# A change to a kernel

A Trainium2 kernel in Tile for eight cores. Each change is traced through the code before it is run; then its result is given, and at the end why.

## The inputs

From the reference program:

~~~python
kernel_name = 'mk_xattn_seq_d1_seqx_r8_24beea'
~~~

The reference program's inputs, by name, type and shape, before any split over the cores:

~~~text
x: bfloat16 [4, 256, 160]
ctx_2048: bfloat16 [4, 1601, 256]
fside_S_0: bfloat16 [256]
L0_xattn_W_q: bfloat16 [160, 160]
L0_xattn_W_k: bfloat16 [256, 160]
L0_xattn_W_v: bfloat16 [256, 160]
L0_xattn_W_k_ip: bfloat16 [256, 160]
L0_xattn_W_v_ip: bfloat16 [256, 160]
L0_xattn_W_out: bfloat16 [160, 160]
L0_xattn_b_out: bfloat16 [160]
~~~

## The kernel

This version passes the check below.

~~~python
import numpy as np
import concourse.bass as bass
import concourse.tile as tile
from concourse import mybir
from concourse.libnrt import PhysicalAddress, get_dma_mask_from_physical, logical_to_physical_core_id
BF = mybir.dt.bfloat16
F32 = mybir.dt.float32
AF = mybir.ActivationFunctionType
OP = mybir.AluOpType
AX = mybir.AxisListType
NG, NJ = 5, 3
NQ = 3
W = 280
UW = 269
SCALE = 8.0 ** -0.5
LN_SCALE = float(2.0 ** 20)
LIMIT = 60.0
def input_shard_spec():
    b = ("core_a", "core_b")
    return {"x": (b, None, None), "ctx_2048": (b, None, None),
            "L0_xattn_W_q": (None, "hbm"), "L0_xattn_W_k": (None, "hbm"), "L0_xattn_W_v": (None, "hbm"),
            "L0_xattn_W_k_ip": (None, "hbm"), "L0_xattn_W_v_ip": (None, "hbm"), "L0_xattn_W_out": ("hbm", None)}
def kernel(tc, ins, outs):
    nc = tc.nc
    out = outs[0]
    x, ctx, fs = ins["x"], ins["ctx_2048"], ins["fside_S_0"]
    wq, wk, wv = ins["L0_xattn_W_q"], ins["L0_xattn_W_k"], ins["L0_xattn_W_v"]
    wki, wvi = ins["L0_xattn_W_k_ip"], ins["L0_xattn_W_v_ip"]
    wo, bo = ins["L0_xattn_W_out"], ins["L0_xattn_b_out"]
    from contextlib import ExitStack
    with ExitStack() as es:
        sb = es.enter_context(tc.tile_pool(name="sb", bufs=1))
        wk_pool = es.enter_context(tc.tile_pool(name="wkp", bufs=2))
        ps = es.enter_context(tc.tile_pool(name="ps", bufs=1, space=bass.MemoryType.PSUM))
        vcopy, acopy, pcopy = nc.vector.tensor_copy, nc.scalar.copy, nc.gpsimd.tensor_copy
        def bank(shape, dt=F32, name="bk", tag="ub"):
            return ps.tile(shape, dt, name=name, tag=tag, bufs=2)
        EC = [sb.tile([128, 12, W], BF, name=f"EC{c}") for c in range(2)]
        main = ctx[0, 0:1536, :].rearrange("(p c) e -> p c e", c=12)
        eye = sb.tile([128, 128], BF, name="eye")
        m16 = sb.tile([128, 4, 4], F32, name="m16")
        maskt = sb.tile([128, 4], F32, name="maskt")
        MK = sb.tile([128, 4, 128], BF, name="MK")
        xt = sb.tile([128, 2, 160], BF, name="xt")
        WQ = sb.tile([80, 176], BF, name="WQ")
        WK = sb.tile([128, 176], BF, name="WK")
        WVI = sb.tile([128, 2, 84], BF, name="WVI")
        WKI = sb.tile([128, 176], BF, name="WKI")
        WVP = sb.tile([128, 2, 80], BF, name="WVP")
        WOT = sb.tile([80, 160], BF, name="WOT")
        WW = sb.tile([120, 160], BF, name="WW")
        m80 = sb.tile([80, 10], F32, name="m80")
        eyeh = sb.tile([128, 128], BF, name="eyeh")
        fsb = sb.tile([128, 2], BF, name="fsb")
        bob = sb.tile([1, 160], BF, name="bob")
        tl = sb.tile([65, 256], BF, name="tl")
        ET5 = sb.tile([128, 5, W], BF, name="ET5")
        warm = sb.tile([128, 512], BF, name="warm")
        ones = sb.tile([128, 128], BF, name="ones")
        one1 = sb.tile([1, 64], BF, name="one1")
        ET_ = mybir.EngineType
        order = es.enter_context(ExitStack())
        order.enter_context(tc.manual_schedule(engines={ET_.PE, ET_.Activation, ET_.DVE, ET_.Pool}))
        nc.scalar.preload_act_table_set("natural_log_exp_and_others")
        nc.vector.memset(warm[:], 0.0)
        nc.vector.memset(eye[:], 1.0)
        nc.vector.memset(m16[:], 1.0)
        nc.gpsimd.affine_select(eye[:], eye[:], [[-1, 128]], OP.is_equal, 0.0, base=0, channel_multiplier=1)
        nc.gpsimd.affine_select(m16[:], m16[:], [[-8, 4], [-32, 4]], OP.is_ge, 0.0, base=0, channel_multiplier=1)
        nc.gpsimd.affine_select(m16[:], m16[:], [[8, 4], [32, 4]], OP.is_ge, 0.0, base=7, channel_multiplier=-1)
        nc.vector.tensor_reduce(maskt[:], m16[:], AX.X, OP.add)
        vcopy(MK[:], maskt[:].unsqueeze(2).to_broadcast([128, 4, 128]))
        nc.sync.dma_start(out=EC[0][:, 0:4, 8:264], in_=main[:, 0:4, :])
        def rows(ap, k):
            return ap.rearrange("(i b k) c -> k i b c", b=2, k=2)[k]
        x0 = x[0, :, :]
        nc.scalar.dma_start(out=xt[0:64], in_=rows(x0, 0))
        nc.gpsimd.dma_start(out=tl[:], in_=ctx[0, 1536:1601, :])
        nc.sync.dma_start(out=xt[64:128], in_=rows(x0, 1))
        nc.scalar.dma_start(out=WK[:, 0:160], in_=wk[:, :].rearrange("(p a) c -> p (a c)", a=2))
        nc.sync.dma_start(out=WQ[:, 0:160], in_=wq[:, :].rearrange("(p a) c -> p (a c)", a=2))
        nc.sync.dma_start(out=EC[0][:, 4:8, 8:264], in_=main[:, 4:8, :])
        nc.scalar.dma_start(out=WVI[:, :, 0:80], in_=wv[:, :].rearrange("(p a) c -> p a c", a=2))
        nc.sync.dma_start(out=EC[0][:, 8:12, 8:264], in_=main[:, 8:12, :])
        for j in range(2):
            nc.sync.dma_start(out=ET5[64 * j:64 * j + 64, :, 8:264],
                              in_=ctx[0, 1536:1600, :].unsqueeze(1).to_broadcast([64, 5, 256]))
        nc.sync.dma_start(out=EC[1][:, :, 8:264], in_=main[:, :, :])
        for k in range(2):
            nc.sync.dma_start(out=fsb[64 * k:64 * k + 64], in_=fs[:].rearrange("(i b k) -> k i b", b=2, k=2)[k])
        nc.sync.dma_start(out=bob[:], in_=bo[:].rearrange("(a c) -> a c", a=1))
        nc.sync.dma_start(out=WKI[:, 0:160], in_=wki[:, :].rearrange("(p a) c -> p (a c)", a=2))
        nc.sync.dma_start(out=WVP[:], in_=wvi[:, :].rearrange("(p a) c -> p a c", a=2))
        nc.sync.dma_start(out=WOT[:], in_=wo[:, :])
        nc.sync.dma_start(out=WW[40:120, :], in_=wo[:, :])
        nc.vector.memset(WQ[:, 160:176], 0.0)
        nc.vector.memset(WK[:, 160:176], 0.0)
        nc.gpsimd.memset(WKI[:, 160:176], 0.0)
        for c in range(2):
            nc.gpsimd.memset(EC[c][:, :, 264:265], 1.0)
        nc.gpsimd.memset(ET5[:, :, 264:265], 1.0)
        nc.gpsimd.memset(ones[:], 4.0)
        nc.gpsimd.memset(one1[:], 0.5)
        nc.gpsimd.memset(m80[:], 1.0)
        nc.gpsimd.affine_select(m80[:], m80[:], [[-8, 10]], OP.is_ge, 0.0, base=0, channel_multiplier=1)
        nc.gpsimd.affine_select(m80[:], m80[:], [[8, 10]], OP.is_ge, 0.0, base=7, channel_multiplier=-1)
        nc.gpsimd.tensor_scalar(eyeh[:], eye[:], 0.5, None, OP.mult)
        lnb = sb.tile([128, 2], F32, name="lnb")
        nc.gpsimd.memset(lnb[:, 0:1], 1e-30)
        nc.gpsimd.memset(lnb[:, 1:2], float(0.5 * np.log(LN_SCALE)))
        def rsqrt(ap):
            nc.scalar.activation(ap, ap, AF.Ln, scale=LN_SCALE, bias=lnb[:, 0:1])
            nc.scalar.activation(ap, ap, AF.Exp, scale=-0.5, bias=lnb[:, 1:2])
        wps = bank([128, 512], F32, "wps", "ua")
        def warmup(k, n):
            for _ in range(k):
                nc.tensor.matmul(wps[:, 0:n], warm[:, 0:128], warm[:, 0:n], start=True, stop=True)
        xT = sb.tile([80, 2, 256], BF, name="xT")
        QR = sb.tile([128, NQ, 256], BF, name="QR")
        QB = [sb.tile([128, 4, 128], BF, name=f"QB_{g}") for g in range(NG)]
        ETs = [sb.tile([128, 2, 4, 128], BF, name=f"ET_{s}") for s in range(NJ)]
        KG = sb.tile([128, NQ, NJ, 128], BF, name="KG")
        VT = sb.tile([128, 12, 84], BF, name="VT")
        def qquads(lo, hi, q_ps):
            for q in range(lo, hi):
                for a in range(2):
                    for r in range(4):
                        nc.tensor.matmul(q_ps[32 * r:32 * r + 32, q - lo, :], WQ[:, 80 * a + 32 * q:80 * a + 32 * q + 32],
                                         xT[:, a, :], start=(a == 0), stop=(a == 1), tile_position=(0, 32 * r),
                                         skip_group_check=True)
            return lambda: vcopy(QR[:, lo:hi, :], q_ps)
        def qmask(g):
            q, m = g // 2, 2 * (g % 2)
            nc.vector.tensor_tensor(QB[g][:].rearrange("p (b j) s -> p b j s", b=2),
                                    QR[:, q, :].rearrange("p (b s) -> p b s", b=2).unsqueeze(2).to_broadcast([128, 2, 2, 128]),
                                    MK[:, m:m + 2].unsqueeze(1).to_broadcast([128, 2, 2, 128]), OP.mult)
        def transposes(s, tps, engs, halves=(0, 1)):
            for eh in halves:
                for c in range(4):
                    nc.tensor.transpose(tps[eh][:, c, :], EC[0][:, 4 * s + c, 8:264].rearrange("p (e a) -> p a e", a=2)[:, eh, :], eye[:])
            for eh in halves:
                if engs[eh]:
                    engs[eh](ETs[s][:, eh], tps[eh])
        def kproj(s, q0, q1, copy, tag):
            kp = bank([128, q1 - q0, 128], F32, "kp", tag)
            for q in range(q0, q1):
                for eh in range(2):
                    for r in range(4):
                        nc.tensor.matmul(kp[32 * r:32 * r + 32, q - q0, :], WK[:, 80 * eh + 32 * q:80 * eh + 32 * q + 32],
                                         ETs[s][:, eh, r, :], start=(eh == 0), stop=(eh == 1),
                                         tile_position=(0, 32 * r), skip_group_check=True)
            return lambda: copy(KG[:, q0:q1, s, :], kp[:])
        def slots(e, c0, c1):
            ap = EC[e][:, c0:c1, :]
            return bass.AP(tensor=ap.tensor, offset=ap.offset, ap=[ap.ap[0], [W, c1 - c0], [UW, 2], [1, 8]])
        def vproj(c0, tag):
            vp = bank([128, 2, 84], F32, "vp", tag)
            for i in range(2):
                c = c0 + i
                for eh in range(2):
                    nc.tensor.matmul(vp[:, i, :], ETs[c // 4][:, eh, c % 4, :], WVI[:, eh, :],
                                     start=(eh == 0), stop=(eh == 1))
            def evac():
                vcopy(VT[:, c0:c0 + 2, :], vp[:])
                fill_v(0, c0, c0 + 2)
                fill_ip(0, c0, c0 + 2)
            return evac
        def fill_v(g, c0=0, c1=12):
            pcopy(slots(g % 2, c0, c1), VT[:, c0:c1, 16 * g:16 * g + 16].rearrange("p c (k d) -> p c k d", k=2))
        def fill_ip(c, c0=0, c1=12):
            pcopy(EC[c][:, c0:c1, 265:269], VT[:, c0:c1, 80:84])
        PT, PTT, UB = {}, {}, {}
        def scores(g, s):
            sc = ps.tile([128, 4, 512], F32, name="sc", tag="sc", bufs=1)
            for r in range(4):
                nc.tensor.matmul(sc[:, r, :], KG[32 * r:32 * r + 32, g // 2, s, :],
                                 QB[g][32 * r:32 * r + 32].rearrange("p h s -> p (h s)"),
                                 start=True, stop=True, tile_position=(32 * r, 0))
            pt = wk_pool.tile([128, 4, 4, 128], BF, name="pt", tag="pt", bufs=7)
            nc.scalar.activation(pt[:].rearrange("p r h s -> p r (h s)"), sc[:], AF.Exp, scale=SCALE)
            PT[g, s] = pt
        def ubank(g, j):
            if (g, j) in UB:
                return UB[g, j], False
            UB[g, j] = bank([128, 512], F32, f"ub{j}", "ua" if j < 2 else "ub")
            return UB[g, j], True
        def umain(g, s, heads, stop=False):
            for j in heads:
                ub, first = ubank(g, j)
                e = EC[g % 2]
                o = 0 if j % 2 == 0 else 8
                for c in range(4):
                    nc.tensor.matmul(ub[:, 0:UW], PT[g, s][:, c, j, :], e[:, 4 * s + c, o:o + UW],
                                     start=(first and c == 0), stop=(stop and c == 3))
        def utail(g, heads, stops=()):
            first = {u: ubank(g, u)[1] for u in heads}
            for u in heads:
                j, bk = u % 2, u // 2
                nc.tensor.matmul(UB[g, u][:, 0:UW], PTT["t"][64 * j:64 * j + 61, g, 128 * bk:128 * bk + 128],
                                 ET5[64 * j:64 * j + 61, g, 8 * j:8 * j + UW],
                                 start=first[u], stop=u in stops, tile_position=(64 * j, 0))
        warmup(5, 512)
        tp0 = [bank([128, 4, 128], BF, "tp0")[:] for _ in range(2)]
        transposes(0, tp0, (vcopy, None), (0,))
        xT_ps = bank([80, 2, 2, 128], BF, "xT_ps", "ua")
        for a in range(2):
            for bk in range(2):
                nc.tensor.transpose(xT_ps[:, a, bk, :], xt[:, bk, :].rearrange("p (c a) -> p a c", a=2)[:, a, :], eye[:])
        acopy(xT[:].rearrange("p a (b s) -> p a b s", b=2), xT_ps[:])
        transposes(0, tp0, (None, vcopy), (1,))
        qquads(0, 1, bank([128, 1, 256], F32, "q0", "ua")[:])()
        kproj(0, 0, 1, acopy, "ub")()
        qmask(0)
        tt = bank([128, 2, 66], BF, "tt", "ua")
        for eh in range(2):
            nc.tensor.transpose(tt[:, eh, 0:65], tl[:].rearrange("p (e a) -> p a e", a=2)[:, eh, :], eye[0:65, 0:65])
        ETT = sb.tile([128, 2, 65], BF, name="ETT")
        vcopy(ETT[:], tt[:, :, 0:65])
        vcopy(WVI[:, :, 80:84], ETT[:, :, 61:65])
        tp1 = bank([128, 2, 4, 128], BF, "tp1")
        transposes(1, [tp1[:, 0], tp1[:, 1]], (vcopy, vcopy))
        scores(0, 0)
        ev = vproj(0, "ua"), vproj(2, "ua")
        ev[0]()
        kproj(1, 0, 1, vcopy, "ub")()
        ev[1]()
        tp2 = bank([128, 2, 4, 128], BF, "tp2")
        transposes(2, [tp2[:, 0], tp2[:, 1]], (vcopy, vcopy))
        qq = qquads(1, 3, bank([128, 2, 256], F32, "q_ps")[:])
        qq()
        scores(0, 1)
        umain(0, 0, (0, 1))
        kproj(2, 0, 1, vcopy, "ub")()
        qmask(1)
        ev = vproj(4, "ub"), vproj(6, "ub")
        ev[0](), ev[1]()
        scores(0, 2)
        KTS = sb.tile([128, NQ, 64], BF, name="KTS")
        KTB = sb.tile([128, NQ, 4, 64], BF, name="KTB")
        VTT = sb.tile([128, 80], BF, name="VTT")
        kt_ps = bank([128, NQ, 64], F32, "kt_ps")
        for q in range(NQ):
            for eh in range(2):
                for r in range(4):
                    nc.tensor.matmul(kt_ps[32 * r:32 * r + 32, q, :], WK[:, 80 * eh + 32 * q:80 * eh + 32 * q + 32],
                                     ETT[:, eh, 0:64], start=(eh == 0), stop=(eh == 1),
                                     tile_position=(0, 32 * r), skip_group_check=True)
        vcopy(KTS[:], kt_ps[:])
        nc.vector.tensor_tensor(KTB[:], KTS[:].unsqueeze(2).to_broadcast([128, NQ, 4, 64]),
                                MK[:, :, 0:64].unsqueeze(1).to_broadcast([128, NQ, 4, 64]), OP.mult)
        umain(0, 1, (0, 1))
        ev = vproj(8, "ub"), vproj(10, "ub")
        ev[0](), ev[1]()
        fill_ip(1)
        fill_v(1)
        scores(1, 0)
        vt_ps = bank([128, 84], F32, "vt_ps")
        for eh in range(2):
            for k in range(2):
                nc.tensor.matmul(vt_ps[64 * k:64 * k + 64, :], ETT[:, eh, 0:64], WVI[:, eh, :],
                                 start=(eh == 0), stop=(eh == 1), tile_position=(0, 64 * k), skip_group_check=True)
        vcopy(VTT[:], vt_ps[:, 0:80])
        vcopy(ET5[:, :, 265:269], vt_ps[:, 80:84].unsqueeze(1).to_broadcast([128, 5, 4]))
        for j in range(2):
            pcopy(ET5[:, :, 269 * j:269 * j + 8], VTT[:].rearrange("p (g q) -> p g q", g=5)[:, :, 8 * j:8 * j + 8])
        kproj(0, 1, 3, vcopy, "ub")()
        umain(0, 2, (0, 1))
        kproj(1, 1, 3, vcopy, "ub")()
        def tails():
            sc = ps.tile([128, 4, 512], F32, name="sc", tag="sc", bufs=1)
            for g in range(NG):
                r, m = g % 4, 2 * (g % 2)
                nc.tensor.matmul(sc[:, r, 256 * (g // 4):256 * (g // 4) + 256],
                                 KTB[32 * r:32 * r + 32, g // 2, m:m + 2].rearrange("p j t -> p (j t)"),
                                 QR[32 * r:32 * r + 32, g // 2, :],
                                 start=True, stop=True, tile_position=(32 * r, 0))
            ptt = sb.tile([128, NG, 256], BF, name="ptt")
            nc.scalar.activation(ptt[:, 0:4], sc[:, :, 0:256], AF.Exp, scale=SCALE)
            nc.scalar.activation(ptt[:, 4], sc[:, 0, 256:512], AF.Exp, scale=SCALE)
            PTT["t"] = ptt
        KB = sb.tile([32, NQ, 4, 4], BF, name="KB")
        VB = sb.tile([80, 10, 4], BF, name="VB")
        SIP = sb.tile([128, 2, 12, 4], F32, name="SIP")
        Y = sb.tile([128, 2, 120], BF, name="Y")
        ipn = sb.tile([128, 4], F32, name="ipn")
        sq = sb.tile([128, 2, 4], BF, name="sq")
        nc.gpsimd.tensor_tensor(sq[:], ETT[:, :, 61:65], ETT[:, :, 61:65], OP.mult)
        fsf = sb.tile([128, 2], F32, name="fsf")
        ipb = []
        def ip_setup1():
            b = bank([128, 512], F32, "ips")
            ipb.append(b)
            ki = b[0:32, 0:12].rearrange("p (u n) -> p u n", n=4)
            for q in range(NQ):
                for eh in range(2):
                    nc.tensor.matmul(ki[:, q, :], WKI[:, 80 * eh + 32 * q:80 * eh + 32 * q + 32], ETT[:, eh, 61:65],
                                     start=(eh == 0), stop=(eh == 1), skip_group_check=True)
            for eh in range(2):
                nc.tensor.matmul(b[0:80, 16:20], WVP[:, eh, :], ETT[:, eh, 61:65],
                                 start=(eh == 0), stop=(eh == 1), skip_group_check=True)
            for eh in range(2):
                nc.tensor.matmul(b[:, 48:52], ones[:], sq[:, eh, :], start=(eh == 0), stop=(eh == 1),
                                 skip_group_check=True)
            nc.vector.tensor_tensor(KB[:], ki.unsqueeze(2).to_broadcast([32, NQ, 4, 4]),
                                    maskt[0:32].unsqueeze(1).unsqueeze(3).to_broadcast([32, NQ, 4, 4]), OP.mult)
            nc.vector.tensor_tensor(VB[:], b[0:80, 16:20].unsqueeze(1).to_broadcast([80, 10, 4]),
                                    m80[:].unsqueeze(2).to_broadcast([80, 10, 4]), OP.mult)
            nc.vector.tensor_scalar(ipn[:], b[:, 48:52], 4e-24, None, OP.max)
            vcopy(fsf[:], fsb[:])
        def ip_setup2():
            (b,) = ipb
            sip = b[:, 64:160]
            for bk in range(2):
                for q in range(NQ):
                    nc.tensor.matmul(sip[:, 48 * bk + 16 * q:48 * bk + 16 * q + 16], QR[0:32, q, 128 * bk:128 * bk + 128],
                                     KB[:, q].rearrange("p j n -> p (j n)"), start=True, stop=True, skip_group_check=True)
            nc.vector.tensor_scalar(SIP[:].rearrange("p b h n -> p (b h n)"), sip, SCALE, None, OP.mult)
        def vo_setup():
            b = bank([128, 512], F32, "vo")
            nc.tensor.matmul(b[0:40, 0:160], VB[:].rearrange("p h n -> p (h n)"), WOT[:], start=True, stop=True)
            vcopy(WW[0:40, :], b[0:40, 0:160])
        kmx = sb.tile([128, NQ], F32, name="kmx")
        ktm = sb.tile([128, NQ], F32, name="ktm")
        qmx = sb.tile([128, NQ], F32, name="qmx")
        zz = sb.tile([128, NQ, 16], BF, name="zz")
        flag = sb.tile([1, 1], mybir.dt.int32, name="flag")
        def kbound(q):
            nc.vector.tensor_reduce(kmx[:, q:q + 1], KG[:, q].rearrange("p s t -> p (s t)"), AX.X, OP.max,
                                    apply_absolute_value=True)
        def qbound():
            nc.vector.tensor_reduce(ktm[:], KTS[:], AX.X, OP.max, apply_absolute_value=True)
            nc.vector.tensor_reduce(qmx[:], QR[:], AX.X, OP.max, apply_absolute_value=True)
        def bound():
            nc.vector.tensor_tensor(kmx[:], kmx[:], ktm[:], OP.max)
            nc.vector.tensor_tensor(kmx[:], kmx[:], qmx[:], OP.mult)
            nc.vector.tensor_tensor(zz[:], kmx[:].unsqueeze(2).to_broadcast([128, NQ, 16]),
                                    m16[:].rearrange("p j r -> p (j r)").unsqueeze(1).to_broadcast([128, NQ, 16]), OP.mult)
        def bound2():
            bd = bank([1, 40], F32, "bd", "ub")
            nc.tensor.matmul(bd[:], ones[:, 0:1], zz[:].rearrange("p q n -> p (q n)")[:, 0:40], start=True, stop=True)
            bm = sb.tile([1, 1], F32, name="bm")
            nc.vector.tensor_reduce(bm[:], bd[:], AX.X, OP.max)
            nc.vector.tensor_scalar(flag[:], bm[:], 4.0 * LIMIT / SCALE, None, OP.is_gt)
        US = {}
        def ucopy(g, pr):
            if pr == 0:
                US[g] = wk_pool.tile([128, 2, 1064], F32, name="us", tag="us", bufs=2)
            for j in (2 * pr, 2 * pr + 1):
                b = (j % 2) * UW
                vcopy(US[g][:, pr, b:b + UW], UB[g, j][:, 0:UW])
        def phase(*gens):
            gens = list(gens)
            while gens:
                for z in list(gens):
                    if next(z, 1):
                        gens.remove(z)
        def finalize(g, by_act=()):
            us = US[g]
            mid = us[:, :, 264:264 + 522].rearrange("p a (b k) -> p a b k", k=261)
            zv = mid[:, :, :, 0]
            ipv = mid[:, :, :, 1:5]
            vv = us[:, :, 0:1060].rearrange("p a (b k) -> p a b k", k=530)[:, :, :, 0:8]
            rz = wk_pool.tile([128, 2, 2], F32, name="rz", tag="rz")
            nsq = wk_pool.tile([128, 2, 2], F32, name="nsq", tag="nsq")
            f = wk_pool.tile([128, 2, 2], F32, name="f", tag="f")
            fu = wk_pool.tile([128, 4, 4], F32, name="fu", tag="fu")
            mx = wk_pool.tile([128, 4], F32, name="mx", tag="mx")
            zi = wk_pool.tile([128, 4], F32, name="zi", tag="zi")
            f4 = fu[:].rearrange("p (a b) n -> p a b n", a=2)
            z4 = zi[:].rearrange("p (a b) -> p a b", a=2)
            nc.vector.reciprocal(rz[:], zv)
            yield 0
            for u in range(4):
                junk = wk_pool.tile([128, 256], BF, name="junk", tag="junk", bufs=4)
                e0 = 8 if u % 2 == 0 else UW
                a, b = u // 2, u % 2
                ev = us[:, a, e0:e0 + 256]
                if a in by_act:
                    nc.scalar.activation(junk[:], ev, AF.Square, scale=rz[:, a, b:b + 1], accum_out=f[:, a, b:b + 1])
                else:
                    nc.vector.scalar_tensor_tensor(junk[:], ev, rz[:, a, b:b + 1], ev, OP.mult, OP.mult,
                                                   accum_out=nsq[:, a, b:b + 1])
                    yield 0
            nc.vector.tensor_tensor(Y[:, :, 40 + 16 * g:56 + 16 * g].rearrange("p a (b d) -> p a b d", b=2), vv,
                                    rz[:].unsqueeze(3).to_broadcast([128, 2, 2, 8]), OP.mult)
            yield 0
            k = 2 - len(by_act)
            nc.vector.tensor_tensor(f[:, 0:k], nsq[:, 0:k], rz[:, 0:k], OP.mult)
            yield 0
            nc.vector.tensor_tensor(f4, ipv, ipn[:].unsqueeze(1).unsqueeze(1).to_broadcast([128, 2, 2, 4]), OP.mult)
            yield 1
            rsqrt(f[:])
            nc.vector.scalar_tensor_tensor(f[:], f[:], 1e12, rz[:], OP.min, OP.mult)
            yield 0
            nc.vector.tensor_tensor(f4, f4, f[:].unsqueeze(3).to_broadcast([128, 2, 2, 4]), OP.mult)
            yield 0
            nc.vector.tensor_tensor(f4, f4, SIP[:, :, 2 * g:2 * g + 2], OP.add)
            yield 0
            nc.vector.tensor_reduce(mx[:], fu[:], AX.X, OP.max)
            yield 0
            nc.vector.tensor_tensor(fu[:], fu[:], mx[:].unsqueeze(2).to_broadcast([128, 4, 4]), OP.subtract)
            yield 1
            nc.scalar.activation(fu[:], fu[:], AF.Exp)
            nc.vector.tensor_reduce(zi[:], fu[:], AX.X, OP.add)
            yield 0
            nc.vector.reciprocal(zi[:], zi[:])
            yield 0
            nc.vector.tensor_tensor(z4, z4, fsf[:].unsqueeze(2).to_broadcast([128, 2, 2]), OP.mult)
            yield 0
            nc.vector.tensor_tensor(Y[:, :, 8 * g:8 * g + 8].rearrange("p a (b n) -> p a b n", b=2), f4,
                                    z4.unsqueeze(3).to_broadcast([128, 2, 2, 4]), OP.mult)
            yield 1
        def small():
            return [wk_pool.tile([128, n], F32, name=nm, tag=nm, bufs=5) for nm, n in (("st", 8), ("wl", 4), ("ful", 4))]
        def finalize_last(g, u, tiles, ub=None, vs=None):
            st, w, fu = tiles
            bk, h = u // 2, 2 * g + u % 2
            nsq, rz, f, nm, zi = (st[:, i:i + 1] for i in range(5))
            if ub is None:
                ub = UB[g, u]
                e0, zc, vc = (8, 264, 0) if u % 2 == 0 else (0, 256, 261)
                vs = ub[:, vc:vc + 8]
            else:
                e0, zc = 0, 256
            junk = wk_pool.tile([128, 256], BF, name="junkl", tag="junkl", bufs=2)
            nc.vector.reciprocal(rz, ub[:, zc:zc + 1])
            nc.scalar.activation(junk[:], ub[:, e0:e0 + 256], AF.Square, scale=rz, accum_out=nsq)
            yield 0
            nc.vector.scalar_tensor_tensor(w[:], ub[:, zc + 1:zc + 5], rz, ipn[:], OP.mult, OP.mult)
            yield 0
            nc.vector.tensor_scalar(Y[:, bk, 40 + 8 * h:48 + 8 * h], vs, rz, None, OP.mult)
            rsqrt(nsq)
            yield 1
            nc.vector.tensor_scalar(f, nsq, 1e12, None, OP.min)
            yield 0
            nc.vector.scalar_tensor_tensor(fu[:], w[:], f, SIP[:, bk, h, :], OP.mult, OP.add)
            yield 0
            nc.vector.tensor_reduce(nm, fu[:], AX.X, OP.max, negate=True)
            nc.scalar.activation(fu[:], fu[:], AF.Exp, bias=nm, accum_out=zi)
            yield 1
            nc.vector.reciprocal(zi, zi)
            yield 0
            nc.vector.tensor_scalar(Y[:, bk, 4 * h:4 * h + 4], fu[:], zi, fsf[:, bk:bk + 1], OP.mult, OP.mult)
            yield 1
        A, B = (0, 1), (2, 3)
        every = [sb.tile([128, 2, 2, 320], BF, name=f"every{b}") for b in range(2)]
        total = [sb.tile([128, 2, 320], BF, name=f"total{b}") for b in range(2)]
        mine = [sb.tile([64, 2, 160], BF, name=f"mine{b}") for b in range(2)]
        tails()
        kproj(2, 1, 3, vcopy, "ub")()
        umain(0, 0, B)
        scores(1, 1)
        utail(0, A, A)
        umain(0, 1, B)
        umain(0, 2, B)
        ucopy(0, 0)
        qmask(2)
        scores(1, 2)
        utail(0, B, B)
        ucopy(0, 1)
        fill_v(2)
        for g in range(1, NG - 1):
            umain(g, 0, A)
            if g == 1:
                ip_setup1()
            if g == 2:
                vo_setup()
            if g == 3:
                bound2()
            scores(g + 1, 0)
            if g == 1:
                rsqrt(ipn[:])
            umain(g, 1, A)
            if g == 1:
                ip_setup2()
            fz = finalize(g - 1)
            phase(fz)
            if g + 2 < NG:
                qmask(g + 2)
            if g == 1:
                kbound(0)
                kbound(1)
            if g == 2:
                for e in every:
                    nc.gpsimd.memset(e[:], 0.0)
                kbound(2)
                qbound()
                bound()
            umain(g, 0, B)
            scores(g + 1, 1)
            utail(g, A + B)
            umain(g, 1, B)
            umain(g, 2, A, True)
            ucopy(g, 0)
            phase(fz)
            scores(g + 1, 2)
            umain(g, 2, B, True)
            ucopy(g, 1)
            if g + 2 < NG:
                fill_v(g + 2)
                phase(fz)
            else:
                old = fz
        g = NG - 1
        tiles = [small() for _ in range(4)]
        last = [finalize_last(g, u, tiles[u]) for u in range(4)]
        umain(g, 0, A)
        umain(g, 1, A)
        utail(g, A + B)
        umain(g, 2, A, True)
        for s in range(NJ):
            umain(g, s, (2,), s == 2)
        for s in range(NJ):
            umain(g, s, (3,), s == 2)
        fz = finalize(g - 1, (1,))
        phase(fz, old)
        phase(fz, last[0])
        phase(fz, last[1])
        phase(last[0])
        phase(last[1], last[0])
        phase(last[2], last[1])
        big = nc.values_load(flag[0:1, 0:1], min_val=0, max_val=1)
        with tc.If(big > 0, preferred_fallthrough_block=True):
            P = sb.tile([128, 4, 384], BF, name="P")
            Pt = sb.tile([128, 64], BF, name="Pt")
            PF = sb.tile([128, 13, 128], BF, name="PF")
            nc.vector.memset(Pt[:], 0.0)
            for i in range(20):
                g, u = i // 4, i % 4
                hd, q = 2 * g + u % 2, g // 2
                sc = ps.tile([128, 4, 512], F32, name="scf", tag="sc", bufs=1)
                for r in range(4):
                    qh = QB[g][32 * r:32 * r + 32, u, :]
                    t0 = 0 if r % 2 == 0 else 29
                    nc.tensor.matmul(sc[:, r, 0:384], qh, KG[32 * r:32 * r + 32, q].rearrange("p s t -> p (s t)"),
                                     start=True, stop=True, tile_position=(32 * r, 0))
                    nc.tensor.matmul(sc[:, r, 384:416], qh, KTS[32 * r:32 * r + 32, q, t0:t0 + 32],
                                     start=True, stop=True, tile_position=(32 * r, 0), skip_group_check=True)
                nm = wk_pool.tile([128, 1], F32, name="nmf", tag="nmf")
                nc.vector.tensor_reduce(nm[:], sc[:, :, 0:416], AX.XY, OP.max, negate=True)
                nc.vector.tensor_scalar(nm[:], nm[:], SCALE, None, OP.mult)
                nc.scalar.activation(P[:], sc[:, :, 0:384], AF.Exp, scale=SCALE, bias=nm[:])
                nc.scalar.activation(Pt[:, 0:32], sc[:, 0, 384:416], AF.Exp, scale=SCALE, bias=nm[:])
                nc.scalar.activation(Pt[:, 32:61], sc[:, 1, 387:416], AF.Exp, scale=SCALE, bias=nm[:])
                pp = ps.tile([128, 4, 1024], BF, name="pp", tag="sc", bufs=1)
                for c in range(12):
                    nc.tensor.transpose(pp[:, c // 4, 128 * (c % 4):128 * (c % 4) + 128],
                                        P[:, c % 4, 128 * (c // 4):128 * (c // 4) + 128], eye[:])
                nc.tensor.transpose(pp[0:64, 3, 0:128], Pt[:], eye[:])
                acopy(PF[:, 0:12, :].rearrange("p (b c) s -> p b (c s)", b=3), pp[:, 0:3, 0:512])
                acopy(PF[0:64, 12, :], pp[0:64, 3, 0:128])
                again = (g, u) == (NG - 1, 3)
                ue = UB[g, u] if again else bank([128, 512], F32, "ue", "ua")
                uv = None if again else bank([128, 512], F32, "uv", "ua")
                for c in range(13):
                    n = 128 if c < 12 else 61
                    lhs = PF[0:n, c, :]
                    if again:
                        re = EC[0][:, c, 8:8 + UW] if c < 12 else ET5[0:n, g, 8:8 + UW]
                        nc.tensor.matmul(ue[:, 0:UW], lhs, re, start=(c == 0), stop=(c == 12))
                        continue
                    re = EC[0][:, c, 8:269] if c < 12 else ET5[0:n, g, 8:269]
                    rv = VT[:, c, 8 * hd:8 * hd + 8] if c < 12 else VTT[0:n, 8 * hd:8 * hd + 8]
                    nc.tensor.matmul(ue[:, 0:261], lhs, re, start=(c == 0), stop=(c == 12))
                    nc.tensor.matmul(uv[:, 0:8], lhs, rv, start=(c == 0), stop=(c == 12))
                if again:
                    continue
                z = finalize_last(g, u, tiles[u] if g == NG - 1 else small(), ue, uv[:, 0:8])
                phase(z)
                if (g, u) != (NG - 1, 2):
                    phase(z)
                    phase(z)
        g = NG - 1
        fin = ps.tile([128, 4, 512], F32, name="fin", tag="sc", bufs=1)
        yT = sb.tile([120, 2, 128], BF, name="yT")
        yT_ps = [fin[0:120, 3 * bk, 0:64].bitcast(BF) for bk in range(2)]
        o_ps = [[fin[0:64, 1 + k, 0:160] for k in range(2)], [bank([64, 160], F32, f"o{k}", "ua")[:] for k in range(2)]]
        def base(bk):
            for k in range(2):
                nc.tensor.matmul(o_ps[bk][k], eyeh[:, 64 * k:64 * k + 64], xt[:, bk, :], start=True, stop=False)
                nc.tensor.matmul(o_ps[bk][k], one1[:], bob[:], start=False, stop=False)
        def project(bk):
            for k in range(2):
                nc.tensor.matmul(o_ps[bk][k], yT[:, bk, 64 * k:64 * k + 64], WW[:], start=False, stop=True)
        phase(last[3])
        phase(last[2])
        phase(last[3])
        phase(last[2])
        nc.tensor.transpose(yT_ps[0], Y[:, 0, :], eye[:])
        acopy(yT[:, 0, :], yT_ps[0])
        base(0)
        base(1)
        project(0)
        phase(last[3])
        nc.tensor.transpose(yT_ps[1], Y[:, 1, :], eye[:])
        vcopy(yT[:, 1, :], yT_ps[1])
        for k in range(2):
            acopy(mine[0][:, k, :], o_ps[0][k])
        project(1)
        for k in range(2):
            (vcopy, acopy)[k](mine[1][:, k, :], o_ps[1][k])
        with tc.collective(replica_groups=[list(range(8))], shared_outs=[e[:] for e in every], sems=2) as cc:
            for bk in range(2):
                for arm in tc.SwitchCoreId([ET_.Pool]):
                    def core(r):
                        return logical_to_physical_core_id(arm.logical - arm.logical % 8 + r, arm.node_id_4, trn_type="TRN2")
                    rank, root = arm.logical % 8, core(0)
                    pa = PhysicalAddress.from_phys(root, node_id=arm.node_id_4)
                    p0 = 64 * (rank // 2 % 2)
                    cc.remote_dma(every[bk][p0:p0 + 64, rank // 4, rank % 2, :], mine[bk][:].rearrange("p k o -> p (k o)"),
                                  remote_sem=cc.sems[bk], pid=pa.pnc, routing_id=pa.rid,
                                  dma_engine_mask=get_dma_mask_from_physical(arm.pa.phys, root))
                    if rank == 0:
                        cc.wait_inc(cc.sems[bk], sum(bin(get_dma_mask_from_physical(core(r), root)).count("1")
                                                     for r in range(8)), acquire=[every[bk][:]])
        for bk in range(2):
            for hb in range(2):
                nc.vector.tensor_tensor(total[bk][:, hb, :], every[bk][:, hb, 0, :], every[bk][:, hb, 1, :], OP.add)
                (nc.sync, nc.scalar)[hb].dma_start(
                    out=out[2 * hb:2 * hb + 2, :, :].rearrange("b (i t k) o -> t (b i) (k o)", t=2, k=2)[bk],
                    in_=total[bk][:, hb, :])
        order.close()
~~~

## The check

Each version is built for the chip and then run in the instruction-level simulator with its race detector on. The run must end, and the outputs must be finite and agree with the reference within bounds. A version can fail by a data race, a semaphore race, a deadlock, NaN or inf, wrong values, a read of memory that it has not written, or a refusal by the build. The simulator fills memory that was never written with NaN and refuses most reads of bytes that still belong to an earlier tile. Tile gives a tile its slot at its first write; tiles of one tag take their slots in the order in which the code first writes them, while other ready work may be reordered; a deadlock over slots is found when the kernel is built.

## Change 1, to the kernel above

~~~diff
--- before.py
+++ after.py
@@ -14,6 +14,8 @@
 UW = 269
 SCALE = 8.0 ** -0.5
 LN_SCALE = float(2.0 ** 20)
+PRE = "f 0 f f 1 f f 00 000 f 11 f f 2 f 00 22"
+POST = "111 3 11 22 2 33 3 33 33"
 LIMIT = 60.0
 def input_shard_spec():
     b = ("core_a", "core_b")
@@ -48,16 +50,14 @@
         WKI = sb.tile([128, 176], BF, name="WKI")
         WVP = sb.tile([128, 2, 80], BF, name="WVP")
         WOT = sb.tile([80, 160], BF, name="WOT")
-        WW = sb.tile([120, 160], BF, name="WW")
+        WW = sb.tile([121, 160], BF, name="WW")
         m80 = sb.tile([80, 10], F32, name="m80")
         eyeh = sb.tile([128, 128], BF, name="eyeh")
         fsb = sb.tile([128, 2], BF, name="fsb")
-        bob = sb.tile([1, 160], BF, name="bob")
         tl = sb.tile([65, 256], BF, name="tl")
         ET5 = sb.tile([128, 5, W], BF, name="ET5")
         warm = sb.tile([128, 512], BF, name="warm")
         ones = sb.tile([128, 128], BF, name="ones")
-        one1 = sb.tile([1, 64], BF, name="one1")
         ET_ = mybir.EngineType
         order = es.enter_context(ExitStack())
         order.enter_context(tc.manual_schedule(engines={ET_.PE, ET_.Activation, ET_.DVE, ET_.Pool}))
@@ -88,7 +88,7 @@
         nc.sync.dma_start(out=EC[1][:, :, 8:264], in_=main[:, :, :])
         for k in range(2):
             nc.sync.dma_start(out=fsb[64 * k:64 * k + 64], in_=fs[:].rearrange("(i b k) -> k i b", b=2, k=2)[k])
-        nc.sync.dma_start(out=bob[:], in_=bo[:].rearrange("(a c) -> a c", a=1))
+        nc.sync.dma_start(out=WW[120:121, :], in_=bo[:].rearrange("(a c) -> a c", a=1))
         nc.sync.dma_start(out=WKI[:, 0:160], in_=wki[:, :].rearrange("(p a) c -> p (a c)", a=2))
         nc.sync.dma_start(out=WVP[:], in_=wvi[:, :].rearrange("(p a) c -> p a c", a=2))
         nc.sync.dma_start(out=WOT[:], in_=wo[:, :])
@@ -100,7 +100,6 @@
             nc.gpsimd.memset(EC[c][:, :, 264:265], 1.0)
         nc.gpsimd.memset(ET5[:, :, 264:265], 1.0)
         nc.gpsimd.memset(ones[:], 4.0)
-        nc.gpsimd.memset(one1[:], 0.5)
         nc.gpsimd.memset(m80[:], 1.0)
         nc.gpsimd.affine_select(m80[:], m80[:], [[-8, 10]], OP.is_ge, 0.0, base=0, channel_multiplier=1)
         nc.gpsimd.affine_select(m80[:], m80[:], [[8, 10]], OP.is_ge, 0.0, base=7, channel_multiplier=-1)
@@ -281,9 +280,10 @@
         KB = sb.tile([32, NQ, 4, 4], BF, name="KB")
         VB = sb.tile([80, 10, 4], BF, name="VB")
         SIP = sb.tile([128, 2, 12, 4], F32, name="SIP")
-        Y = sb.tile([128, 2, 120], BF, name="Y")
+        Y = sb.tile([128, 2, 121], BF, name="Y")
         ipn = sb.tile([128, 4], F32, name="ipn")
         sq = sb.tile([128, 2, 4], BF, name="sq")
+        nc.gpsimd.memset(Y[:, :, 120:121], 0.5)
         nc.gpsimd.tensor_tensor(sq[:], ETT[:, :, 61:65], ETT[:, :, 61:65], OP.mult)
         fsf = sb.tile([128, 2], F32, name="fsf")
         ipb = []
@@ -354,7 +354,7 @@
                 for z in list(gens):
                     if next(z, 1):
                         gens.remove(z)
-        def finalize(g, by_act=()):
+        def finalize(g, by_act=(), early=False):
             us = US[g]
             mid = us[:, :, 264:264 + 522].rearrange("p a (b k) -> p a b k", k=261)
             zv = mid[:, :, :, 0]
@@ -399,8 +399,11 @@
             nc.vector.tensor_reduce(mx[:], fu[:], AX.X, OP.max)
             yield 0
             nc.vector.tensor_tensor(fu[:], fu[:], mx[:].unsqueeze(2).to_broadcast([128, 4, 4]), OP.subtract)
+            if early:
+                nc.scalar.activation(fu[:], fu[:], AF.Exp)
             yield 1
-            nc.scalar.activation(fu[:], fu[:], AF.Exp)
+            if not early:
+                nc.scalar.activation(fu[:], fu[:], AF.Exp)
             nc.vector.tensor_reduce(zi[:], fu[:], AX.X, OP.add)
             yield 0
             nc.vector.reciprocal(zi[:], zi[:])
@@ -425,11 +428,11 @@
             junk = wk_pool.tile([128, 256], BF, name="junkl", tag="junkl", bufs=2)
             nc.vector.reciprocal(rz, ub[:, zc:zc + 1])
             nc.scalar.activation(junk[:], ub[:, e0:e0 + 256], AF.Square, scale=rz, accum_out=nsq)
+            rsqrt(nsq)
             yield 0
             nc.vector.scalar_tensor_tensor(w[:], ub[:, zc + 1:zc + 5], rz, ipn[:], OP.mult, OP.mult)
             yield 0
             nc.vector.tensor_scalar(Y[:, bk, 40 + 8 * h:48 + 8 * h], vs, rz, None, OP.mult)
-            rsqrt(nsq)
             yield 1
             nc.vector.tensor_scalar(f, nsq, 1e12, None, OP.min)
             yield 0
@@ -512,13 +515,13 @@
             umain(g, s, (2,), s == 2)
         for s in range(NJ):
             umain(g, s, (3,), s == 2)
-        fz = finalize(g - 1, (1,))
+        fz = finalize(g - 1, (1,), True)
+        gens = dict(zip("f0123", [fz] + last))
+        def steps(seq):
+            for ch in seq.replace(" ", ""):
+                next(gens[ch])
         phase(fz, old)
-        phase(fz, last[0])
-        phase(fz, last[1])
-        phase(last[0])
-        phase(last[1], last[0])
-        phase(last[2], last[1])
+        steps(PRE)
         big = nc.values_load(flag[0:1, 0:1], min_val=0, max_val=1)
         with tc.If(big > 0, preferred_fallthrough_block=True):
             P = sb.tile([128, 4, 384], BF, name="P")
@@ -549,49 +552,37 @@
                 nc.tensor.transpose(pp[0:64, 3, 0:128], Pt[:], eye[:])
                 acopy(PF[:, 0:12, :].rearrange("p (b c) s -> p b (c s)", b=3), pp[:, 0:3, 0:512])
                 acopy(PF[0:64, 12, :], pp[0:64, 3, 0:128])
-                again = (g, u) == (NG - 1, 3)
-                ue = UB[g, u] if again else bank([128, 512], F32, "ue", "ua")
-                uv = None if again else bank([128, 512], F32, "uv", "ua")
+                ue = bank([128, 512], F32, "ue", "ub")
+                uv = bank([128, 512], F32, "uv", "ub")
                 for c in range(13):
                     n = 128 if c < 12 else 61
                     lhs = PF[0:n, c, :]
-                    if again:
-                        re = EC[0][:, c, 8:8 + UW] if c < 12 else ET5[0:n, g, 8:8 + UW]
-                        nc.tensor.matmul(ue[:, 0:UW], lhs, re, start=(c == 0), stop=(c == 12))
-                        continue
                     re = EC[0][:, c, 8:269] if c < 12 else ET5[0:n, g, 8:269]
                     rv = VT[:, c, 8 * hd:8 * hd + 8] if c < 12 else VTT[0:n, 8 * hd:8 * hd + 8]
                     nc.tensor.matmul(ue[:, 0:261], lhs, re, start=(c == 0), stop=(c == 12))
                     nc.tensor.matmul(uv[:, 0:8], lhs, rv, start=(c == 0), stop=(c == 12))
-                if again:
-                    continue
                 z = finalize_last(g, u, tiles[u] if g == NG - 1 else small(), ue, uv[:, 0:8])
                 phase(z)
-                if (g, u) != (NG - 1, 2):
+                if g < NG - 1 or u == 0:
                     phase(z)
                     phase(z)
-        g = NG - 1
+        yT = sb.tile([121, 2, 128], BF, name="yT")
         fin = ps.tile([128, 4, 512], F32, name="fin", tag="sc", bufs=1)
-        yT = sb.tile([120, 2, 128], BF, name="yT")
-        yT_ps = [fin[0:120, 3 * bk, 0:64].bitcast(BF) for bk in range(2)]
-        o_ps = [[fin[0:64, 1 + k, 0:160] for k in range(2)], [bank([64, 160], F32, f"o{k}", "ua")[:] for k in range(2)]]
+        yT_ps = [fin[0:121, 3, 0:64].bitcast(BF), bank([121, 128], BF, "yt", "ua")[:]]
+        o_ps = [[fin[0:64, 1 + k, 0:160] for k in range(2)], [bank([64, 160], F32, "o10", "ua")[:], fin[0:64, 0, 0:160]]]
         def base(bk):
             for k in range(2):
                 nc.tensor.matmul(o_ps[bk][k], eyeh[:, 64 * k:64 * k + 64], xt[:, bk, :], start=True, stop=False)
-                nc.tensor.matmul(o_ps[bk][k], one1[:], bob[:], start=False, stop=False)
         def project(bk):
             for k in range(2):
                 nc.tensor.matmul(o_ps[bk][k], yT[:, bk, 64 * k:64 * k + 64], WW[:], start=False, stop=True)
-        phase(last[3])
-        phase(last[2])
-        phase(last[3])
-        phase(last[2])
-        nc.tensor.transpose(yT_ps[0], Y[:, 0, :], eye[:])
-        acopy(yT[:, 0, :], yT_ps[0])
         base(0)
         base(1)
+        steps(POST[:-5])
+        nc.tensor.transpose(yT_ps[0], Y[:, 0, :], eye[:])
+        vcopy(yT[:, 0, :], yT_ps[0])
         project(0)
-        phase(last[3])
+        steps(POST[-5:])
         nc.tensor.transpose(yT_ps[1], Y[:, 1, :], eye[:])
         vcopy(yT[:, 1, :], yT_ps[1])
         for k in range(2):
~~~

### Trace

1. The diff, in order.
   - `PRE` and `POST` are new strings of generator steps.
   - `WW` grows to 121 partitions. `bob` and `one1` go, and the bias is loaded by DMA into `WW[120:121, :]`.
   - `Y` gains column 120, set to 0.5 on Pool.
   - `finalize` gains `early`, which moves the Exp before a yield.
   - `finalize_last` calls `rsqrt(nsq)` before its first yield.
   - `phase(...)` calls become `steps(PRE)` and `steps(POST...)`.
   - In the `If`, `ue` and `uv` move from tag `ua` to `ub`, and the `again` branch goes.
   - `yT` has 121 rows. `yT_ps[1]` is a `ua` bank, and `o_ps[1][1]` is `fin` bank 0.
   - `base(0)`, `base(1)` move before the last steps, and the copy of `yT[:, 0]` moves to Vector.

2. Bias path. `WW[0:40]` is written by `vcopy(WW[0:40, :], ...)`, `WW[40:120]` by one DMA and row 120 by the new one. `Y[:, :, 120:121]` is 0.5, so row 120 of `yT` is 0.5 and the product gives 0.5*bias, as `one1` times `bob` did. Only a DMA addresses partition 120 as a start. Contraction over 121 rows is within 128. `bob` and `one1` have no remaining reader in the printed code. This closes on `nc.gpsimd.memset(Y[:, :, 120:121], 0.5)`.

3. Yields of `finalize_last`: after Square and rsqrt (1), `w` (2), the V part of Y (3, value 1), the min (4), `fu` (5), reduce and Exp (6, value 1), reciprocal of `zi` (7), the last write to Y (8, value 1). A full run takes 8 `next` calls. Every read of `UB[g, u]` lies in calls 1 to 3.

4. Yields of `finalize(3, (1,), True)`: reciprocal 1, two Vector heads 2, Y 1, `f` 1, `f4` 1, so 6 calls in `phase(fz, old)`. Remaining: 5 up to the subtract, then 4, which is 9. `PRE` has f once, twice, twice, once, twice, once: 9. The early Exp is issued on call 5 of these and `zi` reads it on call 6. The generator finishes its Y write.

5. Count of the digits.
   - 0: `PRE` has 1 + 2 + 3 + 2 = 8, complete.
   - 1: `PRE` has 1 + 2 = 3, `POST` has 3 + 2 = 5, in total 8, complete.
   - 2: `PRE` has 1 + 2 = 3, `POST` has "22" and "2" = 3, in total 6.
   - 3: `PRE` has none, `POST` has 1 + 2 + 1 + 2 + 2 = 8, complete.

   No `next` meets an exhausted generator, so nothing raises StopIteration.

6. Does anything else finish head 2? Calls 7 and 8 of `last[2]` would run `nc.vector.reciprocal(zi, zi)` and write `Y[:, bk, 4 * h:4 * h + 4]` with bk = 1, h = 8, that is `Y[:, 1, 32:36]`. `finalize(3)` writes columns 24:32 and, in the V part, 88:104. `last[3]` has h = 9 and writes 36:40. The `If` runs only `phase(z)` for u = 2, three calls. No line writes 32:36 in block 1. `nc.tensor.transpose(yT_ps[1], Y[:, 1, :], eye[:])` reads it, so it reads never-written bytes. This is a certain fault at run time.

7. The dependence of `rsqrt(nsq)`, moved forward: Square's accumulator output feeds Ln on the same engine, through the tile `st`, so the dependency is tracked. `f` reads `nsq` on call 4. No fault here.

8. The slots of `ub` in the `If`. The tag has `bufs=2`. By `"ua" if j < 2 else "ub"`, the last two tiles before the `If` are `UB[4, 2]` and `UB[4, 3]`, written by `umain(g, s, (2,), s == 2)` and `umain(g, s, (3,), s == 2)`. `UB[4, 2]` is read by `last[2]` calls 1 to 3, all in `PRE`, so its slot is free before the `If`. `UB[4, 3]` is read by `last[3]` calls 1 to 3, and `PRE` holds no 3. Those reads stand in `POST`, after the `If`.

9. Trip i = 0 (g = 0, u = 0). `ue = bank([128, 512], F32, "ue", "ub")` is first written by the matmul with c = 0 and takes the slot of `UB[4, 2]`. The next matmul writes `uv[:, 0:8]`, the first write of `uv`, also tag `ub`. The slots are now held by `ue` and `UB[4, 3]`. `ue` is read only by `finalize_last` in this trip, after all 13 c values, and its later matmuls stand behind the `uv` write on the in-order PE. `UB[4, 3]` is released only after the Vector and Scalar reads of `last[3]`.

10. Could those reads be moved ahead? They are on DVE and Activation, both under `manual_schedule`, so the written order holds, and the `If` is scheduled as one unit. Neither slot can come free before `uv` needs one. The old version avoided this with `again` reusing `UB[g, u]` and with `ua`, whose tiles `UB[4, 0]` and `UB[4, 1]` had been read before the `If`. Whether `big` is 1 at run time does not matter, since slots are assigned for the body when the kernel is built.

11. Trip i = 19 (g = 4, u = 3), for completeness: `phase(z)` fills `tiles[3]`, yet `last[3]` would still start from `UB[4, 3]` in `POST`, so the fallback's result would be overwritten. This agrees with the mismatch in step 8: the new branch expects head 3 to be past its first three calls.

12. The tail in PSUM. `base(1)` first writes `o10` in `ua`, taking `UB[4, 0]`'s slot, whose readers ended in `PRE`. `yt` then takes `UB[4, 1]`'s slot, whose readers also ended there. `fin` bank 0 holds `o_ps[1][1]`, banks 1 and 2 `o_ps[0]`, bank 3 the first transpose. Each accumulation group has its own bank, so the clearing of written bits over a whole 2 KiB bank, which the Trainium skill's PSUM page describes, hits no open group. `fin[0:121, 3, 0:64].bitcast(BF)` is 128 bf16 columns at unit step, an even count, so the paired writes of a bf16 transpose land correctly. The transpose in `ua` is alone in its bank.

13. Weighing. Two faults stand: the `ub` slot cycle between `uv` and the later reads of `UB[4, 3]`, met during the build, and the unwritten `Y[:, 1, 32:36]`, which only a run would meet as an unwritten read or NaN. The slot cycle comes first and holds on every schedule. The forecast is a deadlock over slots found at build.

Verdict before the run: it deadlocks (chance of passing: 2 in 100).

### Result

The version deadlocked.

~~~text
concourse.bass_interp.DeadlockException: Deadlock detected!
Tile ue_1126 (needed by I-1090, BassTileConditionalBlock from kernel.py::526) is waiting for a slot of tag 'ub' of pool 'ps' (bufs=2); only 1 of that tag's slots is held (by ub3_977), but this control-flow block can't start until as many are free as its body uses.
If the tiles on a line above must be live at the same time, raise bufs= for their tag or give some of them another tag.
Core 0, ins I-2569, InstMatmult from kernel.py::575 deadlocked waiting for instruction I-2515, InstMatmult from kernel.py::550 to start in instruction I-2569
Core 0, ins I-2569, InstMatmult from kernel.py::575 deadlocked waiting for instruction I-1090, BassTileConditionalBlock from kernel.py::526 to start in instruction I-2569
Core 0, ins I-2570, InstMatmult from kernel.py::575 deadlocked waiting for instruction I-2515, InstMatmult from kernel.py::550 to start in instruction I-2570
Core 0, ins I-2570, InstMatmult from kernel.py::575 deadlocked waiting for instruction I-2569, InstMatmult from kernel.py::575 to start in instruction I-2570
Core 0, ins I-2571, InstMatmult from kernel.py::575 deadlocked waiting for instruction I-2570, InstMatmult from kernel.py::575 to start in instruction I-2571
Core 0, ins I-2573, InstTensorScalarPtr from kernel.py::437 deadlocked waiting for instruction I-2430, InstActivati
~~~

## Why change 1 failed

Another version passed the same check. Against the failing version:

~~~diff
--- before.py
+++ after.py
@@ -15,7 +15,7 @@
 SCALE = 8.0 ** -0.5
 LN_SCALE = float(2.0 ** 20)
 PRE = "f 0 f f 1 f f 00 000 f 11 f f 2 f 00 22"
-POST = "111 3 11 22 2 33 3 33 33"
+POST = "111 3 11 222 33 333 22"
 LIMIT = 60.0
 def input_shard_spec():
     b = ("core_a", "core_b")
@@ -552,15 +552,22 @@
                 nc.tensor.transpose(pp[0:64, 3, 0:128], Pt[:], eye[:])
                 acopy(PF[:, 0:12, :].rearrange("p (b c) s -> p b (c s)", b=3), pp[:, 0:3, 0:512])
                 acopy(PF[0:64, 12, :], pp[0:64, 3, 0:128])
-                ue = bank([128, 512], F32, "ue", "ub")
-                uv = bank([128, 512], F32, "uv", "ub")
+                again = (g, u) == (NG - 1, 3)
+                ue = UB[g, u] if again else bank([128, 512], F32, "ue", "ua")
+                uv = None if again else bank([128, 512], F32, "uv", "ua")
                 for c in range(13):
                     n = 128 if c < 12 else 61
                     lhs = PF[0:n, c, :]
+                    if again:
+                        re = EC[0][:, c, 8:8 + UW] if c < 12 else ET5[0:n, g, 8:8 + UW]
+                        nc.tensor.matmul(ue[:, 0:UW], lhs, re, start=(c == 0), stop=(c == 12))
+                        continue
                     re = EC[0][:, c, 8:269] if c < 12 else ET5[0:n, g, 8:269]
                     rv = VT[:, c, 8 * hd:8 * hd + 8] if c < 12 else VTT[0:n, 8 * hd:8 * hd + 8]
                     nc.tensor.matmul(ue[:, 0:261], lhs, re, start=(c == 0), stop=(c == 12))
                     nc.tensor.matmul(uv[:, 0:8], lhs, rv, start=(c == 0), stop=(c == 12))
+                if again:
+                    continue
                 z = finalize_last(g, u, tiles[u] if g == NG - 1 else small(), ue, uv[:, 0:8])
                 phase(z)
                 if g < NG - 1 or u == 0:
@@ -578,11 +585,11 @@
                 nc.tensor.matmul(o_ps[bk][k], yT[:, bk, 64 * k:64 * k + 64], WW[:], start=False, stop=True)
         base(0)
         base(1)
-        steps(POST[:-5])
+        steps(POST)
         nc.tensor.transpose(yT_ps[0], Y[:, 0, :], eye[:])
         vcopy(yT[:, 0, :], yT_ps[0])
         project(0)
-        steps(POST[-5:])
+        steps("33")
         nc.tensor.transpose(yT_ps[1], Y[:, 1, :], eye[:])
         vcopy(yT[:, 1, :], yT_ps[1])
         for k in range(2):
~~~

Inside the `If`, the change takes both fallback banks from tag `ub`: `ue = bank([128, 512], F32, "ue", "ub")` and `uv = bank([128, 512], F32, "uv", "ub")`. The tag has `bufs=2`, and its last two earlier tiles are `UB[4, 2]` and `UB[4, 3]`. `PRE` gives `last[2]` its three bank-reading calls, which frees one slot. It contains no `3`, so every read of `UB[4, 3]` stands in `steps(POST[:-5])`, after the `If`. Under `manual_schedule` those Vector and Scalar reads stay behind the block.

The message states the deciding rule for tag `ub` here: this control-flow block can't start until as many of that tag's slots are free as its body uses. The body needs two and `ub3_977` holds one. `ue_1126`, and with it I-1090, therefore waits for a release that can only follow the block. The matmuls I-2569 to I-2571 are queued up behind it.

The repair puts `ue` and `uv` back on `ua`, where the reads of `UB[4, 0]` and `UB[4, 1]` end in `PRE`. For head 3 it restores `again`, which recomputes into the live `UB[g, u]`. This cures the cycle and lets `last[3]` start from the recomputed bank after the `If`.

On a chip. The build stops while the instructions are being ordered, so no program exists and nothing reaches a chip.

The trace in hindsight. The forecast was right. Steps 8 and 10 decided it: one `ub` slot is held across the `If` by `UB[4, 3]`, whose readers come later in fixed order.

Step 9 is false in "takes the slot of `UB[4, 2]`" and in placing the stall at `uv`. The message names `ue_1126` as waiting: the block needs both slots free before it starts, so neither tile gets one. Step 10 repeats this in "Neither slot can come free before `uv` needs one": the message counts only one slot as held, so the other was already free. Step 13 repeats it in "between `uv` and the later reads of `UB[4, 3]`". Step 13 also undercounts in "Two faults stand": step 11 had found a third, the overwritten fallback result of head 3, which would matter only when `big` is 1 (not run).

The second fault, in step 6, recounts correctly: head 2 gets 3 + 3 = 6 of 8 calls, so `Y[:, 1, 32:36]` stays unwritten (not run). The passing version lacks it: the new `POST` holds five 2s, and 3 + 5 = 8.

To carry over. When tiles inside an `If` change tag under a manual schedule, count the slots that the whole body needs against tiles of that tag whose last reads stand after the block. When generator steps are spelled out as a string, count the calls of each generator against its yields.
